# A change to a kernel

A Trainium2 kernel in raw Bass. Each change is traced through the code before it is run; then its result is given, and at the end why.

## The inputs

From the reference program:

~~~python
kernel_name = 'mk_gps_d1_gnn_r32_a1e355'
~~~

The reference program's inputs, by name, type and shape:

~~~text
x: float32 [3125, 256]
src: int32 [50000]
dst: int32 [50000]
edge_weight: float32 [50000]
L0_gnn_W: float32 [512, 256]
L0_gnn_b: float32 [256]
L0_mix_w_qkv: float32 [768, 256, 5]
L0_mix_bn_gamma: float32 [768]
L0_mix_bn_beta: float32 [768]
L0_mix_w_dw: float32 [768, 1, 5]
L0_mix_w_pw: float32 [768, 32, 1]
L0_mix_w_res: float32 [256, 512, 1]
L0_mix_b_res: float32 [256]
L0_ffn_Wr: float32 [256, 8]
L0_ffn_br: float32 [8]
L0_ffn_ln_g: float32 [8, 256]
L0_ffn_ln_b: float32 [8, 256]
L0_ffn_W1: float32 [8, 256, 1024]
L0_ffn_b1: float32 [8, 1024]
L0_ffn_W2: float32 [8, 1024, 256]
L0_ffn_b2: float32 [8, 256]
~~~

## The kernel

This version passes the check below. Parts that the changes do not touch are left out, as marked.

~~~python
from contextlib import ExitStack
import numpy as np
import concourse.bass as bass
from concourse import mybir
ALU = mybir.AluOpType
ACT = mybir.ActivationFunctionType
AX = mybir.AxisListType.X
F32 = mybir.dt.float32
BF16 = mybir.dt.bfloat16
F16 = mybir.dt.float16
I32 = mybir.dt.int32
ds = bass.ds
N, C, E = 3125, 256, 50000
T = 125
NT = N // T
EC = E // T
KC = 20
NK = EC // KC
GE = 8
GCOL = 3
NQ = GCOL * GE
NF = 6
EG = 128 // GE
KG = (KC * T + NT * (GE - 1)) // GE
assert NK * KC == EC and KG <= GCOL * 128
EB = (NK * KG + NT * (EG - 1)) // EG
BQ = 111
assert EB <= 4 * BQ
SPARE = 4 * BQ * EG
MID = float(KG * GE // 2)
Q3 = 768
OC = Q3 // 128
NG = 16
TC = 500
NE, H = 8, 1024
TB = (2 * N + NE * 127) // 128
ZW = C + NE
LC = 5
ROUND = 12582912.0
CEIL = 127.0 / 128 - 0.5 + 1.0 / 256
FLOOR = -0.5 + 1.0 / 256
SR = 8
YPRE = 18
GP = 2
G0 = GP * OC * 7
G1 = G0 + 18
GT = 32
SEG = NT + 3
def up(n):
    return (n - 1.0) / n - 0.5 + 0.5 / n
def down(n):
    return -0.5 + 0.5 / n
LN_EPS = 1e-5
MAXNORM = float(np.float32(1.0 - 1e-5))
REACH = float(np.arctanh(np.float64(MAXNORM)))
MIN_NORM = 1e-15
ATT_EPS = 1e-15
GR = 15
def need(eng, sem, count):
    if isinstance(count, int) and count <= 0:
        return
    eng.wait_ge(sem, count)
def over(eng, count, ring, body, ahead=0, peel=1):
    last = (count - ahead) // ring
    for t in range(min(peel * ring, count)):
        body(t, t % ring, t // ring)
    if last > peel:
        with eng.Fori(peel, last) as i:
            for s in range(ring):
                body(i * ring + s, s, i)
    for t in range(max(peel, last) * ring, count):
        body(t, t % ring, t // ring)
def mark(seg):
    return G1 + (EB - GT - G1) * seg // SEG
def build(nc, io):
    with ExitStack() as ctx:
        def sb(name, shape, dt=F32):
            return ctx.enter_context(nc.sbuf_tensor(name, shape, dt))
        def sem(name):
            return ctx.enter_context(nc.semaphore(name))
        A = sb("arena_a", [128, OC * N])
        CC = sb("arena_c", [128, NT * C + 2 * N + GR * C])
        D = sb("arena_d", [128, 4 * H])
        ED = sb("arena_e", [128, 4 * H])
        X = sb("x", [128, NT, C])
# ... lines 86 to 90 left out
        bn = sb("bn", [128, 50 * OC])
        def cutter(area):
            at = [0]
            def cut(n, dt=F32):
                a = area[:, at[0]:at[0] + n]
                at[0] += n
                return a if dt == F32 else a.bitcast(dt)
            return cut
        HC = A[:, :].rearrange("p (j n) -> p j n", j=OC)
        W1 = A[:, 0:NE * 2 * H].rearrange("p (e k h) -> p e k h", e=NE, k=2)
        b2s = A[0:3, NE * 2 * H:NE * 2 * H + NE * C // 2].bitcast(BF16).rearrange("p (e c) -> p e c", e=NE)
        ACC = CC[0:T, 0:NT * C].rearrange("p (t c) -> p t c", t=NT)
        S = CC[:, NT * C:NT * C + 2 * N]
        HT = S.rearrange("p (k n) -> p k n", k=2)
        R = CC[:, NT * C + 2 * N:]
        ring = R.rearrange("p (g c) -> p g c", g=GR)
        W2 = CC[:, 0:NE * 8 * C].rearrange("p (e k c) -> p e k c", e=NE, k=8)
        cut = cutter(small)
        iota, ident, tri, ones = [cut(128) for _ in range(4)]
# ... lines 110 to 127 left out
        cut = cutter(A)
        hotq = [cut(NQ * KC // 2, BF16)[0:T, :].rearrange("p (q c) -> p q c", c=KC) for _ in range(2)]
        hotf = [cut(NF * NQ * KC // 2, BF16)[0:T, :].rearrange("p (n c) -> p n c", c=KC) for _ in range(2)]
        cut = cutter(A[:, 15000:])
# ... lines 132 to 136 left out
        cut = cutter(A[:, 15000:])
        prod = [cut(1000, F16)[0:T, :].rearrange("p (t c) -> p t c", c=EC) for _ in range(2)]
        cut = cutter(A[:, 15000:])
        hotp = [cut(64 * KC, BF16)[0:T, :].rearrange("p (n c) -> p n c", c=KC) for _ in range(2)]
        hb = [cut(C)[0:T, :] for _ in range(2)]
        ybuf = [cut(C)[0:T, :] for _ in range(2)]
        cut = cutter(ED)
        field = cut(NF * EC // 2, BF16)[0:T, :].rearrange("p (f c) -> p f c", f=NF)
        iota_c = cut(128 * KC // 2, BF16)[0:T, :].rearrange("p (n c) -> p n c", c=KC)
# ... lines 146 to 148 left out
        didx = cut(NK * GCOL, I32)
        tile_row = cut(BQ, I32)
        cut = cutter(ED)
        recs_raw = cut(4 * 128 * NF // 2, BF16)[0:BQ, :].rearrange("p (q e f) -> p q e f", q=4, f=NF)
        wcols = cut(4 * BQ)
        gix = cut(4 * BQ, I32)
        rowb = cut(2 * BQ, BF16)
        cut = cutter(ED)
        hot = [cut(T * 4, BF16).rearrange("p (n c) -> p n c", c=8) for _ in range(2)]
        cut = cutter(ED[:, 2646:])
        sel = [cut(T) for _ in range(SR)]
        sel_f = ED[:, 2646:2646 + 4 * BQ]
        cut = cutter(R)
        tile_b = cut(EC // 2, BF16)[0:T, :]
        bits_a, bits_b = [cut(EC, I32)[0:T, :] for _ in range(2)]
        gcmp = cut(NK * GCOL * NT).rearrange("p (k g t) -> p k g t", k=NK, g=GCOL)
        ecmp = cut(4 * NT)[0:BQ, :].rearrange("p (q t) -> p q t", q=4)
        etile = cut(4)[0:BQ, :]
        epack = cut(1)[0:BQ, :]
        etile_i = cut(1, I32)[0:BQ, :]
        assert 4 * 64 + EC // 2 + 2 * EC + NK * GCOL * NT + 4 * NT + 6 <= GR * C
        cut = cutter(R[:, GR * C - 256:])
        ident_b, tri_b, ones_b = [cut(64, BF16) for _ in range(3)]
        ident_h = cut(64, F16)
        cut = cutter(R)
# ... lines 174 to 176 left out
        cut = cutter(D)
# ... lines 178 to 182 left out
        gtile, nblk, bcum = [cut(NT) for _ in range(3)]
        cut = cutter(D)
        wq = cut(2 * Q3).rearrange("p (k c) -> p k c", k=2)
        bd = cut(OC * 128).rearrange("p (j c) -> p j c", j=OC)
        wres = cut(4 * C).rearrange("p (k c) -> p k c", k=4)
        bres = cut(C)[0:T, :]
        iota_g = D[:, 4096 - T * 4:4096].bitcast(BF16).rearrange("p (n c) -> p n c", c=8)
        cut = cutter(D)
        oT = [cut(500).rearrange("p (k n) -> p k n", k=4) for _ in range(2)]
        osq = cut(512)[0:T, :]
        cut = cutter(bn)
        dw, gamma, beta, bna, bnb, bnt = [cut(OC) for _ in range(6)]
        bst = cut(42 * OC).rearrange("p (j i k) -> p j i k", j=OC, i=7)
        bmv = cut(2 * OC).rearrange("p (j k) -> p j k", j=OC)
        cut = cutter(S)
        ab = [cut(2 * Q3)[0:T, :] for _ in range(2)]
        den = [cut(512)[0:T, :] for _ in range(2)]
# ... lines 200 to 203 left out
        cut = cutter(D)
        bhi, bmid, blo = [cut(C // 2, BF16)[0:NE, :] for _ in range(3)]
        zT = [cut(2 * T).rearrange("p (k n) -> p k n", k=2) for _ in range(2)]
        cut = cutter(D)
        lists = [cut(2 * LC * 64, BF16)[0:T, :].rearrange("p (i n) -> p i n", i=2 * LC) for _ in range(2)]
        owner = [cut(3 * LC * TB, BF16)[0:T, :].rearrange("p (i f b) -> p i f b", i=2 * LC, f=3) for _ in range(2)]
        cut = cutter(D)
# ... lines 211 to 214 left out
        cut = cutter(A[:, NE * (2 * H + C // 2):])
        xeT = [cut(2 * 128).rearrange("p (k n) -> p k n", k=2) for _ in range(2)]
        ysb = [cut(C) for _ in range(2)]
        cut = cutter(ED)
# ... lines 219 to 228 left out
        cut = cutter(bn)
# ... lines 230 to 235 left out
        ps = ctx.enter_context(nc.psum_tensor("ps", [128, 8, 512], F32))
# ... lines 237 to 242 left out
        pool_c = sem("pool_c")
# ... lines 244 to 256 left out
        e_scat, e_tr, e_rec = sem("edge_scattered"), sem("edge_transposed"), sem("edge_records")
# ... lines 258 to 264 left out
        p_h, p_s, a_h, a_s, a_root = sem("mix_h"), sem("mix_s"), sem("mix_h_out"), sem("mix_s_out"), sem("mix_root")
        v_eps, a_den, v_at = sem("mix_eps"), sem("mix_den"), sem("mix_attention")
        p_tr, a_oT, a_sq, p_ft, a_out = sem("mix_tr"), sem("mix_oT"), sem("mix_sq"), sem("mix_ft"), sem("mix_out")
        recs_in = sem("recs_in")
        gix_ready = sem("gix_ready")
        gth = [sem(f"gathered{k}") for k in range(GR)]
        hot_ready, selm, g_mm, g_acc = sem("selection_hot"), sem("selection_ready"), sem("g_mm"), sem("g_acc")
        n_v = sem("node_v")
        z_ready, z_tr, z_T, z_lg = sem("z_ready"), sem("z_tr"), sem("z_T"), sem("z_lg")
        routed, prefixed = sem("routed"), sem("prefixed")
        tok_slots = sem("token_slots_ready")
        zb_ready, z_put, z_out, g_ready, g_out = sem("z_bias_ready"), sem("z_scaled"), sem("z_stored"), sem("gates_ready"), sem("gates_stored")
        base_out = sem("out_base_stored")
# ... lines 278 to 286 left out
        def _(sp):
# ... lines 288 to 323 left out
            sp.dma_start(recs_raw.rearrange("p q e f -> p q (e f)"),
                         io["rec_d"][0:SPARE, :].rearrange("(q p g) n -> p q (g n)", q=4, p=BQ)).then_inc(recs_in, 16)
            sp.wait_ge(mixed, 1)
            for e in range(NE):
# ... lines 328 to 346 left out
        def _(pool):
            P = nc.gpsimd
            count = [0]
            def chain(ins):
                count[0] += 1
                ins.then_inc(pool_step, 1)
                pool.wait_ge(pool_step, count[0])
            P.iota(iota, [[1, 128]], base=0, channel_multiplier=0, allow_small_or_imprecise_dtypes=True).then_inc(pool_c, 1)
            P.iota(pcol, [[0, 1]], base=0, channel_multiplier=1, allow_small_or_imprecise_dtypes=True).then_inc(pool_c, 1)
            P.memset(zero, 0.0).then_inc(zeroed, 1)
            P.iota(jcol, [[1, 4]], base=0, channel_multiplier=4, allow_small_or_imprecise_dtypes=True).then_inc(pool_c, 1)
            P.iota(lval, [[128, GCOL]], base=0, channel_multiplier=1, allow_small_or_imprecise_dtypes=True).then_inc(pool_c, 1)
            P.iota(spare.rearrange("p k g -> p (k g)"), [[128, NK * GCOL]], base=SPARE, channel_multiplier=1,
                   allow_small_or_imprecise_dtypes=True).then_inc(pool_c, 1)
            P.iota(iota_c, [[1, 128], [0, KC]], base=0, channel_multiplier=0, allow_small_or_imprecise_dtypes=True).then_inc(pool_c, 1)
            P.iota(iota_g, [[1, T], [0, 8]], base=0, channel_multiplier=0, allow_small_or_imprecise_dtypes=True).then_inc(pool_c, 1)
            pool.wait_ge(ld_edges, 32)
            pool.wait_ge(e_bits, 2)
            P.tensor_copy(field[:, 1, :], bits_a)
            P.tensor_copy(field[:, 0, :], bits_b)
            chain(P.tensor_copy(field[:, 3, :], w_e))
            chain(P.tensor_tensor(w_e, w_e, field[:, 3, :], ALU.subtract))
            chain(P.tensor_copy(field[:, 4, :], w_e))
            P.tensor_tensor(field[:, 5, :], w_e, field[:, 4, :], ALU.subtract).then_inc(e_field, 1)
            kt = "p (k t) -> p k t"
            gfirst_k = gfirst.rearrange(kt, k=NK)
            koff_k, delta_k = koff.rearrange(kt, k=NK), delta.rearrange(kt, k=NK)
            ng_k, gcum2_k = [a.rearrange("p (t k) -> p k t", t=NT) for a in (ng, gcum2)]
            pool.wait_ge(e_groups, 1)
            pool.wait_ge(pool_c, 7)
            chain(P.tensor_tensor(delta_k, gcum2_k, ng_k, ALU.subtract))
            chain(P.tensor_tensor(delta_k, delta_k, gfirst_k, ALU.subtract))
            pool.wait_ge(e_small, 1)
            chain(P.tensor_tensor(delta_k, delta_k, nblk.unsqueeze(1).to_broadcast([128, NK, NT]), ALU.add))
            P.tensor_copy(koff_k[:, :, 0:1], delta_k[:, :, 0:1])
            chain(P.tensor_tensor(koff_k[:, :, 1:NT], delta_k[:, :, 1:NT], delta_k[:, :, 0:NT - 1], ALU.subtract))
# ... lines 383 to 385 left out
            chain(last)
            P.tensor_tensor(gcmp, gcmp, koff_k.unsqueeze(2).to_broadcast([128, NK, GCOL, NT]), ALU.mult).then_inc(e_offs, 1)
            pool.wait_ge(e_first, 1)
            l3 = lval.unsqueeze(1).to_broadcast([128, NK, GCOL])
# ... lines 390 to 410 left out
            for k in range(2):
                pool.wait_ge(y_out[k], 16 * len(range(k, NT, 2)))
            pool.wait_ge(gix_ready, 1)
            for b in range(EB):
                need(pool, g_mm, b - GR + 1)
                pool.indirect_dma_start(ring[:, b % GR, :], None, io["y_d"],
                                        bass.IndirectOffsetOnAxis(gix[:, b:b + 1], 0)).then_inc(gth[b % GR], 16)
            pool.wait_ge(l_idx, 1)
            pool.wait_ge(z_out, 16 * (NT // 5))
            pool.wait_ge(g_out, 16)
            def fetch_tokens(b):
                need(pool, m_xt, b - 3)
                need(pool, m_wc, b - 3)
                pool.indirect_dma_start(xsb[b % 4], None, io["z_d"],
                                        bass.IndirectOffsetOnAxis(fetch[:, b:b + 1], 0)).then_inc(xs_in[b % 4], 16)
# ... lines 426 to 428 left out
            for b in range(TB):
# ... lines 430 to 433 left out
                pool.indirect_dma_start(io["out"], bass.IndirectOffsetOnAxis(home[:, b:b + 1], 0), ysb[b % 2], None,
                                        compute_op=ALU.add, oob_is_err=True).then_inc(added, 16)
            pool.wait_ge(added, 16 * TB)
        @block.tensor
        def _(pe):
# ... lines 439 to 443 left out
            nc.tensor.matmul(ps[0:T, 1, 0:NT * NK], tri_b[0:T, 0:T], tot_b, start=True, stop=True)
            nc.tensor.matmul(ps[:, 2, 0:NT * NK], ones_b[0:T, :], tot_b, start=True, stop=True).then_inc(e_pre, 1)
            pe.wait_ge(ld_g, 48)
            def turn(t):
                pe.wait_ge(hb_ready, t + 1)
                need(pe, tp_evac, t - 1)
                for k in range(2):
                    mm = nc.tensor.transpose(ps[:, 4 - 2 * (t % 2), 128 * k:128 * k + T],
                                             hb[t % 2][:, 128 * k:128 * k + 128], ident[0:T, 0:T])
                mm.then_inc(tp_done, 1)
            def nodes(t):
                pe.wait_ge(tp_evac, t + 1)
                need(pe, y_ready, t - 2)
                need(pe, acc_ready, t - 2)
                for k in range(2):
                    mm = nc.tensor.matmul(ps[0:T, 5 + t % 3, :], HT[:, k, T * t:T * t + T], gnn2[:, k, :], start=(k == 0), stop=(k == 1))
                mm.then_inc(y_mm, 1)
            def sum_slots(u):
                pe.wait_ge(e_prod, u + 1)
                for t in range(5):
                    mm = nc.tensor.matmul(ps[0:T, 3, 0:EC], ident_h[0:T, 0:T], prod[u % 2][:, t, :], start=(u == 0 and t == 0),
                                          stop=(u == 4 and t == 4))
                mm.then_inc(e_slot, 1)
# ... lines 467 to 491 left out
            mm.then_inc(e_tr, 1)
            pe.wait_ge(e_rec, 3)
            pe.wait_ge(y_ready, NT)
            pe.wait_ge(acc_ready, NT)
            def sum_edges(b):
                pe.wait_ge(gth[b % GR], 16 * (b // GR + 1))
                pe.wait_ge(selm, b + 1)
                need(pe, g_acc, b - 1)
                nc.tensor.matmul(ps[0:T, 6 + b % 2, 0:C], sel[b % SR], ring[:, b % GR, :],
                                 start=True, stop=True).then_inc(g_mm, 1)
            pe.wait_ge(ld_w, 16 * 11)
            def project(n):
                i, j = n // OC, n % OC
                w = min(TC, N - i * TC)
                need(pe, qk_act, n - OC + 1)
                for k in range(2):
                    mm = nc.tensor.matmul(ps[:, j, 0:w], wq[:, k, 128 * j:128 * j + 128], HT[:, k, i * TC:i * TC + w],
                                          start=(k == 0), stop=(k == 1))
                mm.then_inc(qk_mm, 1)
# ... lines 511 to 516 left out
            def channel_rows(t):
                pe.wait_ge(hc_ready, OC)
                pe.wait_ge(qk_act, OC * 7)
                need(pe, a_h, t)
                for j in range(OC):
                    mm = nc.tensor.transpose(psf[0:T, 128 * j:128 * j + 128], HC[:, j, T * t:T * t + T], ident)
                mm.then_inc(p_h, 1)
            def channel_sums(t):
                pe.wait_ge(bd_ready, 1)
                need(pe, a_s, t)
                for j in range(OC):
                    mm = nc.tensor.matmul(psf[0:T, 1024 + 128 * j:1152 + 128 * j], HC[:, j, T * t:T * t + T], bd[:, j, :],
                                          start=True, stop=True)
                mm.then_inc(p_s, 1)
            def mix_transpose(t):
                pe.wait_ge(v_at, 5 * (t + 1))
                need(pe, a_oT, t)
                for k in range(4):
                    mm = nc.tensor.transpose(ps[:, 4, 128 * k:128 * k + T], o[t % 2][:, 128 * k:128 * k + 128], ident[0:T, 0:T])
                mm.then_inc(p_tr, 1)
            def mix_out(t):
                pe.wait_ge(a_oT, t + 1)
                need(pe, a_out, t)
                for k in range(4):
                    mm = nc.tensor.matmul(ps[0:T, 5, 0:C], oT[t % 2][:, k, :], wres[:, k, :],
                                          start=(k == 0), stop=(k == 3))
                mm.then_inc(p_ft, 1)
# ... lines 544 to 562 left out
            for b in range(EB - GT, EB):
                sum_edges(b)
            pe.wait_ge(g_acc, EB)
            def logits(t, s):
                need(pe, z_T, t + 1)
                for k in range(2):
                    mm = nc.tensor.matmul(ps[0:T, 7, ds(t * NE, NE)], zT[s][:, k, :], Wr[:, k, :], start=(k == 0), stop=(k == 1))
                mm.then_inc(z_lg, 1)
            def token_transposes(t, s, r):
                need(pe, z_ready, t + 1)
                need(pe, z_T, t - 1)
                for k in range(2):
                    mm = nc.tensor.transpose(ps[:, s % 2, 128 * k:128 * k + T], xb[s][:, 128 * k:128 * k + 128], ident[0:T, 0:T])
                mm.then_inc(z_tr, 1)
                if not isinstance(t, int) or t >= 1:
                    logits(t - 1, 1 - s % 2)
# ... lines 579 to 581 left out
            nc.tensor.matmul(ps[0:T, 0, 0:200], tri[0:T, 0:T], msum, start=True, stop=True)
            nc.tensor.matmul(ps[0:T, 1, 0:200], ones[0:T, 0:T], msum, start=True, stop=True).then_inc(prefixed, 1)
            for g in range(NT // LC):
                pe.wait_ge(l_hot, g + 1)
# ... lines 586 to 596 left out
            def ex_x(b, s, r):
                pe.wait_ge(xs_in[s], 16 * (r + 1))
                need(pe, m_xe, 2 * b)
                for k in range(2):
                    mm = nc.tensor.transpose(ps[:, 6, 128 * k:128 * k + 128], xsb[s][:, 128 * k:128 * k + 128], ident)
                mm.then_inc(m_xt, 1)
            def ex_1(b, s):
                need(pe, m_xe, 2 * (b + 1))
                need(pe, m_w1, b + 1)
                need(pe, m_ge, b - 1)
                for j in range(8):
                    for k in range(2):
                        mm = nc.tensor.matmul(psf[:, 1024 * s + 128 * j:1024 * s + 128 * j + 128],
                                              W1b[s][:, k, 128 * j:128 * j + 128], xeT[s][:, k, :],
                                              start=(k == 0), stop=(k == 1))
                mm.then_inc(m_g1, 1)
            def ex_2(b, s, e):
                need(pe, m_ge, b + 1)
                need(pe, m_y, b - 1)
                out = ps[:, 4 + s, 0:C]
                nc.tensor.matmul(out, ones3[0:3, :], b2s[:, ds(e, 1), :], start=True, stop=False)
                for k in range(8):
                    mm = nc.tensor.matmul(out, gel[s][:, 128 * k:128 * k + 128], W2[:, ds(e, 1), k, :], start=False, stop=(k == 7))
                mm.then_inc(m_g2, 1)
            def expert_of(b):
                return pe.value_load(expert_row[0:1, ds(b, 1)], min_val=0, max_val=NE - 1)
            ex_x(0, 0, 0)
            def experts(b, s, r):
                ex_1(b, s % 2)
                if not isinstance(b, int) or b + 1 < TB:
                    ex_x(b + 1, (s + 1) % 4, r + (s + 1) // 4)
                if not isinstance(b, int) or b >= 1:
                    ex_2(b - 1, (s + 1) % 2, expert_of(b - 1))
# ... lines 630 to 632 left out
        def _(act):
# ... lines 634 to 636 left out
            act.wait_ge(e_mem, 1)
            nc.scalar.activation(rank, member, ACT.Copy).then_inc(e_cast, 1)
            act.wait_ge(row_in, 1)
            nc.scalar.activation(nrm, tmpa, ACT.Sqrt).then_inc(row_out, 1)
# ... lines 641 to 646 left out
            def make_h(t):
                need(act, tp_done, t - 1)
                nc.scalar.activation(hb[t % 2], X[0:T, t, :], ACT.Identity, bias=hbias[:, t:t + 1],
                                     scale=scl[:, t:t + 1]).then_inc(hb_ready, 1)
            def turn_out(t):
                act.wait_ge(tp_done, t + 1)
                nc.scalar.activation(HT[:, :, T * t:T * t + T],
                                     ps[:, 4 - 2 * (t % 2), 0:256].rearrange("p (k n) -> p k n", k=2)[:, :, 0:T],
                                     ACT.Copy).then_inc(tp_evac, 1)
            def nodes_out(t):
                act.wait_ge(y_mm, t + 1)
                need(act, y_out[t % 2], 16 * (t // 2))
                nc.scalar.activation(ybuf[t % 2], ps[0:T, 5 + t % 3, C:2 * C], ACT.Copy, scale=rs1[:, t:t + 1]).then_inc(y_ready, 1)
                nc.scalar.activation(ACC[:, t, :], ps[0:T, 5 + t % 3, 0:C], ACT.Copy, scale=rs1[:, t:t + 1]).then_inc(acc_ready, 1)
            make_h(0)
            make_h(1)
# ... lines 663 to 667 left out
            def stage_out(k):
                act.wait_ge(e_mm, k + 1)
                act.wait_ge(e_dest, 1)
                nc.scalar.activation(stage[:, k, :, :].rearrange("p g (e f) -> p f (g e)", f=NF),
                                     ps[:, k % 2, 0:NF * NQ].rearrange("p (f q) -> p f q", f=NF), ACT.Copy).then_inc(e_stage, 1)
            for k in range(NK):
                stage_out(k)
                t = YPRE + k
                if t + 2 < NT:
                    make_h(t + 2)
                if t + 1 < NT:
                    turn_out(t + 1)
                if t < NT:
                    nodes_out(t)
            act.wait_ge(gix_ready, 1)
            act.wait_ge(e_rec, 3)
            def select(b):
                if b >= EB:
                    return
                act.wait_ge(hot_ready, b // 8 + 1)
                need(act, g_mm, b - SR + 1)
                nc.scalar.activation(sel[b % SR], hot[b // 8 % 2][:, :, b % 8], ACT.Copy, scale=wcols[:, b:b + 1]).then_inc(selm, 1)
            def project_out(n):
                i, j = n // OC, n % OC
                w = min(TC, N - i * TC)
                act.wait_ge(qk_mm, n + 1)
                nc.scalar.activation(HC[:, j, i * TC:i * TC + w], ps[:, j, 0:w], ACT.Copy).then_inc(qk_act, 1)
            AH = 6
            for b in range(AH):
                select(b)
            for n in range(7 * OC):
                project_out(n)
                for b in range(GP * n, GP * n + GP):
                    select(b + AH)
            act.wait_ge(row_in, 4)
            nc.scalar.activation(bnt, bnt, ACT.Sqrt).then_inc(row_out, 1)
            act.wait_ge(bn_ready, 1)
            for j in range(OC):
                nc.scalar.activation(HC[:, j, :], HC[:, j, :], ACT.Relu, bias=bnb[:, j:j + 1],
                                     scale=bna[:, j:j + 1]).then_inc(hc_ready, 1)
                for b in range(G0 + 3 * j, G0 + 3 * j + 3):
                    select(b + AH)
            def rows_out(t):
                act.wait_ge(p_h, t + 1)
                need(act, v_at, 5 * (t - 1))
                h = psf[0:T, 0:Q3]
                nc.scalar.activation(ab[t % 2][:, 0:Q3], h, ACT.Copy)
                need(act, a_s, t)
                nc.scalar.activation(squares, h, ACT.Square, accum_out=sq_h[:, t:t + 1]).then_inc(a_h, 1)
            def sums_out(t):
                act.wait_ge(p_s, t + 1)
                s2 = psf[0:T, 1024:1024 + Q3]
                v_out = ab[t % 2][:, Q3:].rearrange("p (g c) -> p g c", g=8)
                v_in = s2.rearrange("p (g c) -> p g c", g=8)
                nc.scalar.activation(v_out[:, :, 0:64], v_in[:, :, 0:64], ACT.Relu)
                nc.scalar.activation(v_out[:, :, 64:96], v_in[:, :, 64:96], ACT.Copy)
                act.wait_ge(a_h, t + 1)
                nc.scalar.activation(squares, s2, ACT.Square, accum_out=sq_s[:, t:t + 1]).then_inc(a_s, 1)
                act.wait_ge(a_s, t + 1)
                nc.scalar.activation(root[:, t:t + 1], sq_h[:, t:t + 1], ACT.Sqrt, bias=sq_s[:, t:t + 1]).then_inc(a_root, 1)
            def denominators(t):
                act.wait_ge(v_eps, t + 1)
                nc.scalar.activation(den[t % 2].rearrange("p (g c) -> p g c", g=NG),
                                     ab[t % 2].rearrange("p (g c) -> p g c", g=NG)[:, :, 64:96], ACT.Identity,
                                     bias=epsc[:, t:t + 1]).then_inc(a_den, 1)
            def mix_copy(t):
                act.wait_ge(p_tr, t + 1)
                need(act, p_ft, t - 1)
                nc.scalar.activation(oT[t % 2], ps[:, 4, :].rearrange("p (k n) -> p k n", k=4)[:, :, 0:T], ACT.Copy).then_inc(a_oT, 1)
                need(act, a_sq, t)
                nc.scalar.activation(osq, o[t % 2], ACT.Square, accum_out=o2[:, t:t + 1]).then_inc(a_sq, 1)
            def mix_store(t):
                act.wait_ge(p_ft, t + 1)
                nc.scalar.activation(HC[0:T, 0:4, T * t:T * t + C // 4],
                                     ps[0:T, 5, 0:C].rearrange("p (q c) -> p q c", q=4), ACT.Copy).then_inc(a_out, 1)
            for s in range(SEG):
                lo, hi = mark(s), mark(s + 1)
                cut4 = [lo + (hi - lo) * q // 4 for q in range(5)]
                if 1 <= s < NT + 1:
                    denominators(s - 1)
                for b in range(cut4[0], cut4[1]):
                    select(b + AH)
                if s < NT:
                    rows_out(s)
                for b in range(cut4[1], cut4[2]):
                    select(b + AH)
                if s < NT:
                    sums_out(s)
                for b in range(cut4[2], cut4[3]):
                    select(b + AH)
                if 2 <= s < NT + 2:
                    mix_copy(s - 2)
                for b in range(cut4[3], cut4[4]):
                    select(b + AH)
                if s >= 3:
                    mix_store(s - 3)
            act.wait_ge(a_sq, NT)
            nc.scalar.activation(tmpa, o2, ACT.Sqrt).then_inc(row_out, 1)
            for t in range(NT):
                if t % 2 == 1:
                    select(EB - GT + t // 2 + AH)
                act.wait_ge(ft_ready, t + 1)
                need(act, f2_ready, t - 1)
                nc.scalar.activation(junk[t % 2].rearrange("p (q c) -> p q c", q=4), HC[0:T, 0:4, T * t:T * t + C // 4], ACT.Square,
                                     accum_out=f2[:, t:t + 1]).then_inc(f2_ready, 1)
            act.wait_ge(f2_ready, NT)
            nc.scalar.activation(tmpa, f2, ACT.Sqrt).then_inc(row_out, 1)
            act.wait_ge(row_in, 5)
            nc.scalar.activation(tmpb, tmpa, ACT.Tanh).then_inc(row_out, 1)
            for b in range(EB - GT + NT // 2 + AH, EB):
                select(b)
            act.wait_ge(row_in, 6)
            nc.scalar.activation(tmpb, tmpa, ACT.Sqrt).then_inc(row_out, 1)
            act.wait_ge(row_in, 7)
            nc.scalar.activation(tmpb, tmpa, ACT.Sqrt).then_inc(row_out, 1)
            def z_copy(t, s, r):
                need(act, z_tr, t + 1)
                need(act, z_lg, t - 1)
                act.sem_inc(act_go, 1)
                nc.scalar.activation(zT[s % 2], ps[:, s % 2, 0:256].rearrange("p (k n) -> p k n", k=2)[:, :, 0:T], ACT.Copy).then_inc(z_T, 1)
            over(act, NT, 4, z_copy)
            act.wait_ge(zb_ready, 1)
            act.wait_ge(base_out, 16 * (NT // 5))
            act.wait_ge(z_ready, NT)
            for t in range(NT):
                nc.scalar.activation(X[0:T, t, :], X[0:T, t, :], ACT.Identity, bias=zbias[:, t:t + 1],
                                     scale=rz[:, t:t + 1]).then_inc(z_put, 1)
            act.wait_ge(row_in, 8)
            nc.scalar.activation(e21, e21, ACT.Exp).then_inc(row_out, 1)
            for g in range(NT // LC):
                act.wait_ge(l_hot, g + 1)
                nc.scalar.activation(owner[g % 2][:, :, 1, :], owner[g % 2][:, :, 0, :], ACT.Copy, scale=pone[0:T, :]).then_inc(l_own, 1)
            def gelu(b, s, r):
                need(act, m_g1, b + 1)
                need(act, m_gb, 3 * (b + 1))
                need(act, m_g2, b - 1)
                for j in range(8):
                    ins = nc.scalar.activation(gel[s % 2][:, 128 * j:128 * j + 128],
                                               psf[:, 1024 * (s % 2) + 128 * j:1024 * (s % 2) + 128 * j + 128], ACT.Gelu,
                                               bias=b1c[s % 2][:, j:j + 1])
                ins.then_inc(m_ge, 1)
                if not isinstance(b, int) or b >= 1:
                    y_copy(b - 1, (s + 3) % 4)
            def y_copy(b, s):
                need(act, m_g2, b + 1)
                need(act, m_wc, b + 1)
                need(act, added, 16 * (b - 1))
                nc.scalar.activation(ysb[s % 2], ps[:, 4 + s % 2, 0:C], ACT.Copy, scale=wcol[:, s:s + 1]).then_inc(m_y, 1)
            over(act, TB, 4, gelu)
            y_copy(TB - 1, (TB - 1) % 4)
        @block.vector
        def _(v):
            V = nc.vector
            count = [0]
            def chain(ins):
                count[0] += 1
                ins.then_inc(dve_step, 1)
                v.wait_ge(dve_step, count[0])
            V.memset(ones, 1.0)
            V.memset(ones3, 1.0)
            V.memset(ones_b, 1.0)
            v.wait_ge(pool_c, 2)
            V.tensor_scalar(tri, iota, pcol, None, ALU.is_gt)
            V.tensor_scalar(tri_b, iota, pcol, None, ALU.is_gt)
# ... lines 832 to 858 left out
            def layer_aggr():
                chain(V.tensor_tensor(tmpa, stats[:, :, 2], stats[:, :, 5], ALU.add))
                V.tensor_tensor(mean_, stats[:, :, 1], stats[:, :, 4], ALU.add)
                chain(V.tensor_tensor(tmpb, stats[:, :, 1], stats[:, :, 4], ALU.subtract))
                chain(V.scalar_tensor_tensor(tmpb, tmpb, 0.25, tmpb, ALU.mult, ALU.mult))
                chain(V.tensor_scalar(mean_, mean_, 0.5, None, ALU.mult))
                chain(V.scalar_tensor_tensor(var_, tmpa, 1.0 / C, tmpb, ALU.mult, ALU.add))
# ... lines 866 to 933 left out
            v.wait_ge(e_field, 2)
            for u in range(5):
                need(v, e_slot, u - 1)
                V.scalar_tensor_tensor(prod[u % 2].rearrange("p t c -> p (t c)"), rank_f[:, 5 * EC * u:5 * EC * (u + 1)], -MID,
                                       member_f[:, 5 * EC * u:5 * EC * (u + 1)], ALU.add, ALU.mult).then_inc(e_prod, 1)
            nb = BQ
            v.wait_ge(pool_c, 7)
            chain(V.tensor_tensor(ecmp, jcol[0:nb, :].unsqueeze(2).to_broadcast([nb, 4, NT]),
                                  bcum[0:nb, :].unsqueeze(1).to_broadcast([nb, 4, NT]), ALU.is_ge))
            chain(V.tensor_reduce(etile, ecmp, AX, ALU.add))
            chain(V.tensor_scalar(etile, etile, NT - 1.0, None, ALU.min))
            chain(V.tensor_copy(epack, etile[:, 3:4]))
            for q in (2, 1):
# ... lines 947 to 959 left out
            for k in range(NK):
                cols = slice(KC * k, KC * k + KC)
                h = k % 2
                need(v, e_mm, k - 1)
                V.tensor_tensor(hotp[h], e_p[:, cols].unsqueeze(1).to_broadcast([T, 128, KC]), iota_c, ALU.is_equal)
                chain(V.tensor_tensor(hotq[h], e_q[:, cols].unsqueeze(1).to_broadcast([T, NQ, KC]), iota_c[:, 0:NQ, :], ALU.is_equal))
                V.tensor_tensor(hotf[h].rearrange("p (f q) c -> p f q c", f=NF), hotq[h].unsqueeze(1).to_broadcast([T, NF, NQ, KC]),
                                field[:, :, cols].unsqueeze(2).to_broadcast([T, NF, NQ, KC]), ALU.mult).then_inc(e_hot, 1)
            v.wait_ge(ld_w, 16 * 11)
            v.wait_ge(ld_bd, 64)
            for j in range(OC):
                ins = V.tensor_scalar(bd[:, j, :], bd[:, j, :], dw[:, j:j + 1], None, ALU.mult)
            ins.then_inc(bd_ready, 1)
            v.wait_ge(e_tr, 1)
            psb = psf[:, 0:NF * 256].bitcast(BF16).rearrange("p (f q n) -> p f q n", f=NF, q=4)[:, :, :, 0:BQ]
            w4, row4, gix4 = [a.rearrange("p (q n) -> p q n", q=4) for a in (wcols, rowb, gix)]
            high4 = sel_f.rearrange("p (q n) -> p q n", q=4)
            V.tensor_copy(row4, psb[:, 2, :, :])
            V.tensor_copy(high4, psb[:, 0, :, :])
            chain(V.tensor_copy(w4, psb[:, 3, :, :]))
            V.tensor_tensor(gix4, high4, psb[:, 1, :, :], ALU.add).then_inc(gix_ready, 1)
            chain(V.tensor_tensor(w4, w4, psb[:, 4, :, :], ALU.add))
            chain(V.tensor_tensor(w4, w4, psb[:, 5, :, :], ALU.add))
            v.wait_ge(gix_ready, 1)
            v.sem_inc(e_rec, 3)
            def hots(n):
                if 8 * n >= EB:
                    return
                need(v, selm, min(8 * (n - 1), EB))
                V.tensor_tensor(hot[n % 2], rowb[:, 8 * n:8 * n + 8].unsqueeze(1).to_broadcast([128, T, 8]), iota_g,
                                ALU.is_equal).then_inc(hot_ready, 1)
            hots(0)
            hots(1)
            v.wait_ge(tile_row_in, 16)
            v.wait_ge(acc_init, NT)
            packed = [0]
            def add_sums(b):
                if b % 4 == 0:
                    packed[0] = v.value_load(tile_row[0:1, b // 4:b // 4 + 1], min_val=0, max_val=32 ** 4 - 1)
                t = nc.s_assert_within((packed[0] >> 5 * (b % 4)) & 31, 0, NT - 1,
                                       skip_runtime_bounds_check_because="each digit is clipped to NT - 1")
                v.wait_ge(g_mm, b + 1)
                need(v, g_acc, b)
                part = ACC[:, ds(t, 1), :].rearrange("p a c -> p (a c)")
                V.tensor_tensor(part, part, ps[0:T, 6 + b % 2, 0:C], ALU.add).then_inc(g_acc, 1)
                if b % 8 == 7:
                    hots(b // 8 + 2)
            def project_stats(n):
                i, j = n // OC, n % OC
                w = min(TC, N - i * TC)
                v.wait_ge(qk_act, n + 1)
                V.bn_stats(bst[:, j, i, :], HC[:, j, i * TC:i * TC + w]).then_inc(qk_dve, 1)
            for n in range(7 * OC):
                if n >= 1:
                    project_stats(n - 1)
                for b in range(GP * n, GP * n + GP):
                    add_sums(b)
            project_stats(7 * OC - 1)
# ... lines 1018 to 1029 left out
            def shrink(t):
                v.wait_ge(a_root, t + 1)
                V.tensor_scalar(epsc[:, t:t + 1], root[:, t:t + 1], ATT_EPS / REACH, ATT_EPS, ALU.mult, ALU.max).then_inc(v_eps, 1)
            def grouped(a):
                return a.rearrange("p (g c) -> p g c", g=NG)
            def key_sums(t):
                v.wait_ge(a_s, t + 1)
                need(v, v_at, 5 * t)
                V.tensor_reduce(ksum, grouped(ab[t % 2])[:, :, 32:64], AX, ALU.add).then_inc(v_at, 1)
            def inverses(t):
                v.wait_ge(a_den, t + 1)
                V.reciprocal(rden, den[t % 2]).then_inc(v_at, 1)
            def values(t):
                v.wait_ge(v_at, 5 * t + 2)
                V.tensor_tensor(grouped(vr), grouped(rden), grouped(ab[t % 2])[:, :, 64:96], ALU.mult).then_inc(v_at, 1)
            def queries(t):
                v.wait_ge(v_at, 5 * t + 3)
                V.tensor_tensor(grouped(rden), grouped(vr), grouped(ab[t % 2])[:, :, 0:32], ALU.mult).then_inc(v_at, 1)
            def products(t):
                v.wait_ge(v_at, 5 * t + 4)
                need(v, p_tr, t - 1)
                need(v, a_sq, t - 1)
                V.tensor_tensor(grouped(o[t % 2]), grouped(rden), ksum.unsqueeze(2).to_broadcast([T, NG, 32]), ALU.mult).then_inc(v_at, 1)
            for s in range(SEG):
                lo, hi = mark(s), mark(s + 1)
# ... lines 1055 to 1110 left out
            for b in range(done + 1 + NT // 2, EB):
                add_sums(b)
            v.wait_ge(g_acc, EB)
            v.wait_ge(b_in, 16)
            chain(V.tensor_copy(bhi, b2f))
# ... lines 1116 to 1135 left out
            def normalise2(t, s, r):
                need(v, z_tr, t - 3)
                V.tensor_scalar(xb[s], X[0:T, ds(t, 1), :].rearrange("p a c -> p (a c)"), mean_[:, ds(t, 1)],
                                rstd[:, ds(t, 1)], ALU.subtract, ALU.mult).then_inc(z_ready, 1)
# ... lines 1140 to 1143 left out
            eidx = iota[0:T, 0:NE].unsqueeze(1).to_broadcast([T, NT, NE])
            def best(values, m, idx, hot):
                chain(V.tensor_reduce(m, values, AX, ALU.max))
                chain(V.tensor_tensor(t1, values, m.unsqueeze(2).to_broadcast([T, NT, NE]), ALU.is_equal))
                chain(V.tensor_scalar(t1, t1, -100.0, 100.0, ALU.mult, ALU.add))
                chain(V.tensor_tensor(t1, t1, eidx, ALU.add))
                chain(V.tensor_reduce(idx, t1, AX, ALU.min))
                chain(V.tensor_tensor(hot, eidx, idx.unsqueeze(2).to_broadcast([T, NT, NE]), ALU.is_equal))
# ... lines 1152 to 1188 left out
            def slot_lists(g):
                n, o = 2 * LC, 2 * LC * g
                need(v, l_mm, g - 1)
                V.tensor_tensor(lists[g % 2], slot_p[:, o:o + n].unsqueeze(2).to_broadcast([T, n, 128]),
                                iota[0:T, :].unsqueeze(1).to_broadcast([T, n, 128]), ALU.is_equal)
                own = owner[g % 2][:, :, 0, :]
                V.tensor_tensor(own, slot_q[:, o:o + n].unsqueeze(2).to_broadcast([T, n, TB]),
                                iota[0:T, 0:TB].unsqueeze(1).to_broadcast([T, n, TB]), ALU.is_equal).then_inc(l_hot, 1)
            def slot_tiles(g):
                v.wait_ge(l_hot, g + 1)
                V.tensor_tensor(owner[g % 2][:, :, 2, :].rearrange("p (t c) b -> p t c b", c=2),
                                owner[g % 2][:, :, 0, :].rearrange("p (t c) b -> p t c b", c=2),
                                iota[0:T, LC * g:LC * g + LC].unsqueeze(2).unsqueeze(3).to_broadcast([T, LC, 2, TB]),
                                ALU.mult).then_inc(l_tile, 1)
# ... lines 1203 to 1237 left out
            def expert_v(b, s, r):
                if not isinstance(b, int) or b + 1 < TB:
                    expert_in(b + 1, (s + 1) % 4)
            over(v, TB, 4, expert_v, ahead=1)
INPUTS = ["x", "src", "dst", "edge_weight", "gnn_W", "gnn_b", "w_qT", "bn_gamma", "bn_beta", "w_dw", "w_pwT",
          "w_resT", "b_res", "Wr", "br", "ln_gT", "ln_bT", "W1", "b1T", "W2", "b2"]
def kernel(x, src, dst, edge_weight, L0_gnn_W, L0_gnn_b, L0_mix_w_qkv, L0_mix_bn_gamma, L0_mix_bn_beta,
# ... lines 1245 to 1248 left out
    def by_chunk(a):
        return np.asarray(a).reshape(OC, 128).T
# ... lines 1251 to 1257 left out
    for name, value in zip(INPUTS, values):
        a = np.ascontiguousarray(value)
        arrays["in_" + name] = a
        io[name] = nc.dram_tensor("in_" + name, a.shape, mybir.dt.from_np(a.dtype), kind="ExternalInput").ap()
    io["out"] = nc.dram_tensor("out", (N + 128, C), F32, kind="ExternalOutput").ap()
    io["y_d"] = nc.dram_tensor("y_d", (N, C), F32, kind="Internal").ap()
    io["rec_d"] = nc.dram_tensor("rec_d", (SPARE + NK * GCOL * 128, GE * NF), BF16, kind="Internal").ap()
    io["z_d"] = nc.dram_tensor("z_d", (N, ZW), F32, kind="Internal").ap()
# ... lines 1266 to 1268 left out
~~~

## The check

Each version is built for the chip and then run in the instruction-level simulator with its race detector on. The run must end, and the outputs must be finite and agree with the reference within bounds. A version can fail by a data race, a semaphore race, a deadlock, NaN or inf, wrong values, a read of memory that it has not written, or a refusal by the build. The simulator fills memory that was never written with NaN and refuses most reads of bytes that still belong to an earlier tile. The race detector takes semaphore waits and drains, with what follows from them, as order. Queue order serves between TensorE's matmuls and transposes, except in the row-tile case below; on another engine it does not order a compute instruction's write after an earlier compute instruction's read, whatever the distance. It also counts as data races, when nothing orders them, two engines on one PSUM bank and 32-partition quadrant, reads included; two matmuls from different row tiles of one tiling mode into one bank and quadrant; and two Pool instructions in which different Q7 cores both read or both write the same 16 partitions, the cores being counted from each operand's start partition. A wait on an engine's compute instruction covers its earlier compute instructions. Most reads of SBUF or PSUM bytes last written under another tensor's name are refused, padding included.

## Change 1, to the kernel above

~~~diff
--- before.py
+++ after.py
@@ -40,6 +40,7 @@
 CEIL = 127.0 / 128 - 0.5 + 1.0 / 256
 FLOOR = -0.5 + 1.0 / 256
 SR = 8
+AH = 6
 YPRE = 18
 GP = 2
 G0 = GP * OC * 7
@@ -152,12 +153,10 @@
         recs_raw = cut(4 * 128 * NF // 2, BF16)[0:BQ, :].rearrange("p (q e f) -> p q e f", q=4, f=NF)
         wcols = cut(4 * BQ)
         gix = cut(4 * BQ, I32)
-        rowb = cut(2 * BQ, BF16)
-        cut = cutter(ED)
-        hot = [cut(T * 4, BF16).rearrange("p (n c) -> p n c", c=8) for _ in range(2)]
-        cut = cutter(ED[:, 2646:])
+        rowf = cut(4 * BQ)
+        cut = cutter(ED[:, 2868:])
         sel = [cut(T) for _ in range(SR)]
-        sel_f = ED[:, 2646:2646 + 4 * BQ]
+        sel_f = ED[:, 2868:2868 + 4 * BQ]
         cut = cutter(R)
         tile_b = cut(EC // 2, BF16)[0:T, :]
         bits_a, bits_b = [cut(EC, I32)[0:T, :] for _ in range(2)]
@@ -186,7 +185,6 @@
         bd = cut(OC * 128).rearrange("p (j c) -> p j c", j=OC)
         wres = cut(4 * C).rearrange("p (k c) -> p k c", k=4)
         bres = cut(C)[0:T, :]
-        iota_g = D[:, 4096 - T * 4:4096].bitcast(BF16).rearrange("p (n c) -> p n c", c=8)
         cut = cutter(D)
         oT = [cut(500).rearrange("p (k n) -> p k n", k=4) for _ in range(2)]
         osq = cut(512)[0:T, :]
@@ -268,7 +266,7 @@
         recs_in = sem("recs_in")
         gix_ready = sem("gix_ready")
         gth = [sem(f"gathered{k}") for k in range(GR)]
-        hot_ready, selm, g_mm, g_acc = sem("selection_hot"), sem("selection_ready"), sem("g_mm"), sem("g_acc")
+        selm, g_mm, g_acc = sem("selection_ready"), sem("g_mm"), sem("g_acc")
         n_v = sem("node_v")
         z_ready, z_tr, z_T, z_lg = sem("z_ready"), sem("z_tr"), sem("z_T"), sem("z_lg")
         routed, prefixed = sem("routed"), sem("prefixed")
@@ -359,7 +357,6 @@
             P.iota(spare.rearrange("p k g -> p (k g)"), [[128, NK * GCOL]], base=SPARE, channel_multiplier=1,
                    allow_small_or_imprecise_dtypes=True).then_inc(pool_c, 1)
             P.iota(iota_c, [[1, 128], [0, KC]], base=0, channel_multiplier=0, allow_small_or_imprecise_dtypes=True).then_inc(pool_c, 1)
-            P.iota(iota_g, [[1, T], [0, 8]], base=0, channel_multiplier=0, allow_small_or_imprecise_dtypes=True).then_inc(pool_c, 1)
             pool.wait_ge(ld_edges, 32)
             pool.wait_ge(e_bits, 2)
             P.tensor_copy(field[:, 1, :], bits_a)
@@ -679,34 +676,19 @@
                     turn_out(t + 1)
                 if t < NT:
                     nodes_out(t)
-            act.wait_ge(gix_ready, 1)
-            act.wait_ge(e_rec, 3)
-            def select(b):
-                if b >= EB:
-                    return
-                act.wait_ge(hot_ready, b // 8 + 1)
-                need(act, g_mm, b - SR + 1)
-                nc.scalar.activation(sel[b % SR], hot[b // 8 % 2][:, :, b % 8], ACT.Copy, scale=wcols[:, b:b + 1]).then_inc(selm, 1)
             def project_out(n):
                 i, j = n // OC, n % OC
                 w = min(TC, N - i * TC)
                 act.wait_ge(qk_mm, n + 1)
                 nc.scalar.activation(HC[:, j, i * TC:i * TC + w], ps[:, j, 0:w], ACT.Copy).then_inc(qk_act, 1)
-            AH = 6
-            for b in range(AH):
-                select(b)
             for n in range(7 * OC):
                 project_out(n)
-                for b in range(GP * n, GP * n + GP):
-                    select(b + AH)
             act.wait_ge(row_in, 4)
             nc.scalar.activation(bnt, bnt, ACT.Sqrt).then_inc(row_out, 1)
             act.wait_ge(bn_ready, 1)
             for j in range(OC):
                 nc.scalar.activation(HC[:, j, :], HC[:, j, :], ACT.Relu, bias=bnb[:, j:j + 1],
                                      scale=bna[:, j:j + 1]).then_inc(hc_ready, 1)
-                for b in range(G0 + 3 * j, G0 + 3 * j + 3):
-                    select(b + AH)
             def rows_out(t):
                 act.wait_ge(p_h, t + 1)
                 need(act, v_at, 5 * (t - 1))
@@ -741,31 +723,19 @@
                 nc.scalar.activation(HC[0:T, 0:4, T * t:T * t + C // 4],
                                      ps[0:T, 5, 0:C].rearrange("p (q c) -> p q c", q=4), ACT.Copy).then_inc(a_out, 1)
             for s in range(SEG):
-                lo, hi = mark(s), mark(s + 1)
-                cut4 = [lo + (hi - lo) * q // 4 for q in range(5)]
                 if 1 <= s < NT + 1:
                     denominators(s - 1)
-                for b in range(cut4[0], cut4[1]):
-                    select(b + AH)
                 if s < NT:
                     rows_out(s)
-                for b in range(cut4[1], cut4[2]):
-                    select(b + AH)
                 if s < NT:
                     sums_out(s)
-                for b in range(cut4[2], cut4[3]):
-                    select(b + AH)
                 if 2 <= s < NT + 2:
                     mix_copy(s - 2)
-                for b in range(cut4[3], cut4[4]):
-                    select(b + AH)
                 if s >= 3:
                     mix_store(s - 3)
             act.wait_ge(a_sq, NT)
             nc.scalar.activation(tmpa, o2, ACT.Sqrt).then_inc(row_out, 1)
             for t in range(NT):
-                if t % 2 == 1:
-                    select(EB - GT + t // 2 + AH)
                 act.wait_ge(ft_ready, t + 1)
                 need(act, f2_ready, t - 1)
                 nc.scalar.activation(junk[t % 2].rearrange("p (q c) -> p q c", q=4), HC[0:T, 0:4, T * t:T * t + C // 4], ACT.Square,
@@ -774,8 +744,6 @@
             nc.scalar.activation(tmpa, f2, ACT.Sqrt).then_inc(row_out, 1)
             act.wait_ge(row_in, 5)
             nc.scalar.activation(tmpb, tmpa, ACT.Tanh).then_inc(row_out, 1)
-            for b in range(EB - GT + NT // 2 + AH, EB):
-                select(b)
             act.wait_ge(row_in, 6)
             nc.scalar.activation(tmpb, tmpa, ACT.Sqrt).then_inc(row_out, 1)
             act.wait_ge(row_in, 7)
@@ -972,7 +940,7 @@
             ins.then_inc(bd_ready, 1)
             v.wait_ge(e_tr, 1)
             psb = psf[:, 0:NF * 256].bitcast(BF16).rearrange("p (f q n) -> p f q n", f=NF, q=4)[:, :, :, 0:BQ]
-            w4, row4, gix4 = [a.rearrange("p (q n) -> p q n", q=4) for a in (wcols, rowb, gix)]
+            w4, row4, gix4 = [a.rearrange("p (q n) -> p q n", q=4) for a in (wcols, rowf, gix)]
             high4 = sel_f.rearrange("p (q n) -> p q n", q=4)
             V.tensor_copy(row4, psb[:, 2, :, :])
             V.tensor_copy(high4, psb[:, 0, :, :])
@@ -982,14 +950,14 @@
             chain(V.tensor_tensor(w4, w4, psb[:, 5, :, :], ALU.add))
             v.wait_ge(gix_ready, 1)
             v.sem_inc(e_rec, 3)
-            def hots(n):
-                if 8 * n >= EB:
+            def select(b):
+                if b >= EB:
                     return
-                need(v, selm, min(8 * (n - 1), EB))
-                V.tensor_tensor(hot[n % 2], rowb[:, 8 * n:8 * n + 8].unsqueeze(1).to_broadcast([128, T, 8]), iota_g,
-                                ALU.is_equal).then_inc(hot_ready, 1)
-            hots(0)
-            hots(1)
+                need(v, g_mm, b - SR + 1)
+                V.tensor_scalar(sel[b % SR], iota[:, 0:T], rowf[:, b:b + 1], wcols[:, b:b + 1], ALU.is_equal, ALU.mult).then_inc(selm, 1)
+            v.wait_ge(e_rec, 3)
+            for b in range(AH):
+                select(b)
             v.wait_ge(tile_row_in, 16)
             v.wait_ge(acc_init, NT)
             packed = [0]
@@ -1002,8 +970,7 @@
                 need(v, g_acc, b)
                 part = ACC[:, ds(t, 1), :].rearrange("p a c -> p (a c)")
                 V.tensor_tensor(part, part, ps[0:T, 6 + b % 2, 0:C], ALU.add).then_inc(g_acc, 1)
-                if b % 8 == 7:
-                    hots(b // 8 + 2)
+                select(b + AH)
             def project_stats(n):
                 i, j = n // OC, n % OC
                 w = min(TC, N - i * TC)
~~~

### Trace

1. The diff, hunk by hunk.
 - Constants: `AH = 6` becomes a module constant.
 - Layout: `rowb` (222 words, BF16) becomes `rowf` (444 words, F32); both `hot` buffers go; `sel` and `sel_f` start at ED word 2868 instead of 2646.
 - D: the `iota_g` view (words 3596 to 4096) goes.
 - Semaphores: `hot_ready` goes.
 - Pool: the instruction `P.iota(iota_g, ...).then_inc(pool_c, 1)` goes.
 - Scalar queue: `select`, its two opening waits and every call go.
 - Vector queue: `row4` now lands in `rowf`; `hots` becomes `select(b)`, a `tensor_scalar` that compares and multiplies, with `need(v, g_mm, b - SR + 1)` and `selm` incremented there; `v.wait_ge(e_rec, 3)` and six selects are added; `select(b + AH)` ends each `add_sums`.

2. Layout of ED. `recs_raw` takes 4*128*6/2 = 1536 words, `wcols` ends at 1980, `gix` at 2424, `rowf` at 2868. `sel` takes 8*125 = 1000 words and ends at 3868; `sel_f` ends at 3312. ED has 4096 words. Could `sel` now reach `tile_row`, which the sums read to the end? `field` takes 1200 words and `iota_c` 1280, giving 2480. The definitions in between are left out; if they hold only `stage`, with 20*144/2 = 1440 words, `didx` begins at 3920 and `tile_row` at 3980, ending at 4091. That reading keeps 3868 below both. The left-out lines prevent a full proof, but nothing printed shows an overlap.

3. Are the new operands legal? `V.tensor_scalar(sel[b % SR], iota[:, 0:T], rowf[:, b:b + 1], wcols[:, b:b + 1], ALU.is_equal, ALU.mult)` has one SBUF tensor input [128, 125] F32 and two [P, 1] scalars. The Trainium skill on scalar operands requires two such scalars to share a dtype; both are F32. The output is F32 in SBUF and the partitions all start at 0. This closes.

4. Who writes `rowf` before the first select? `V.tensor_copy(row4, psb[:, 2, :, :])` fills columns 0 to 443 on 128 partitions. The later `chain(V.tensor_copy(w4, ...))` waits on a newer Vector instruction and so covers it. EB: KG = (2500 + 175)//8 = 334, and EB = (20*334 + 375)//16 = 7055//16 = 440, so column 439 is the last read. `wcols` is finished by two chained adds. `sel_f` shares bytes with `sel[0]` to `sel[3]`: its reader is the `gix4` add, and `v.wait_ge(gix_ready, 1)` stands before the selects. Ordered.

5. The sel ring by hand. First trips: selects 0 to 5 need `g_mm` at most -2, so none waits. `add_sums(0)` waits `g_mm` 1, then `select(6)` needs -1. `add_sums(1)` leads to `select(7)` with need 0; `add_sums(2)` leads to `select(8)` in slot 0, need `g_mm` 1. Middle: after `add_sums(200)`, `select(206)` takes slot 6 and needs 199, while `g_mm` 201 was already awaited; the slot's previous reader was matmul 198. Last: `add_sums(433)` makes select 439; from b = 434 the guard `b >= EB` returns. The tensor queue's `pe.wait_ge(selm, b + 1)` stays at most six ahead of the sums. No cycle appears here.

6. Removed waits on the Scalar queue: `gix_ready` 1, `e_rec` 3, `hot_ready`, and `g_mm` waits inside select. Does `project_out` write HC too soon over the hot buffers in A? It waits for `qk_mm`, whose matmuls follow `pe.wait_ge(e_rec, 3)` on the tensor queue, and `e_rec` is incremented after the Vector engine has drained the record work. The hot buffers in A are thus past their use before any HC write. This is covered by the remaining chain.

7. Removed Vector wait: `need(v, selm, min(8 * (n - 1), EB))` guarded the `hot` buffers only, which are gone. `e_rec` receives its 3 from `v.sem_inc(e_rec, 3)` just above the new wait, so that wait passes if reached.

8. Removed Pool instruction. Does any wait count it? The increments of `pool_c`, in the Pool block from its first line, are:
 - before: `iota` 1, `pcol` 2, `jcol` 3, `lval` 4, `spare` 5, `iota_c` 6, `iota_g` 7; the `zero` memset increments `zeroed`, not `pool_c`.
 - after: the list stops at `iota_c`, value 6.
 The waits are `v.wait_ge(pool_c, 2)`, which 6 satisfies, then `pool.wait_ge(pool_c, 7)` after `e_groups`, and `v.wait_ge(pool_c, 7)` before `ecmp`. Neither 7 is touched by any hunk.

9. Could a seventh increment come from elsewhere? The Pool block is printed without a gap from `P.iota(iota, ...)` to `pool.wait_ge(pool_c, 7)`. After the iotas, the increments in between go to `pool_step` through `chain`, or to `e_field`; `pool_step` is a different semaphore. Anything later on the Pool queue sits behind the wait. No printed line of another engine increments `pool_c`, and the earlier total of exactly 7 matched the waits in full. An increment in a left-out line of another block would be needed to rescue it; nothing printed suggests one.

10. Following the failure. Pool passes `pool.wait_ge(e_groups, 1)`, arrives at `pool.wait_ge(pool_c, 7)` with the semaphore at 6 and stops. It never executes `chain(P.tensor_tensor(delta_k, gcum2_k, ng_k, ALU.subtract))`, so `e_offs` is never incremented, and the later record scatter and the gathers never start. The Vector queue, after its five `prod` instructions, stops at its own `v.wait_ge(pool_c, 7)`. The tensor queue is later left waiting for `e_hot`, which that Vector queue was to give. All of this is independent of timing.

11. Remaining places. Removing the D view frees words and adds none. The new selects, the `sel` ring and the `rowf` reads all lie far behind the Vector wait on 7, so whatever they might do is never reached. The early part of the kernel up to the stall is otherwise unchanged, except for the missing iota, whose only reader was `hots`. A race there has no new access to arise from.

12. Weighing. The selection rewrite is consistent in slots, counts and operands. The certain fault is the count: six increments against two waits for seven, met before any new instruction runs. The forecast is a deadlock, with Pool and Vector waiting for ever on `pool_c`. The residual doubt is an unseen increment of `pool_c` in left-out lines.

Verdict before the run: it deadlocks (chance of passing: 3 in 100).

### Result

The version deadlocked.

~~~text
DeadlockException: Deadlock detected!
simulate(): machine quiescent with 54 timeline(s) still parked — deadlock:
  core 0 I-109: parked on SemWait { wait: SyncWait { sync_type: semaphore, id: 146, ant_name: Some("etile_ready"), wait_mode: sem_ge_imm, wait_value: Some(1), wait_reg: None }, receive_overhead_ns: 0 }
  core 0 I-205: parked on SemWait { wait: SyncWait { sync_type: semaphore, id: 113, ant_name: Some("pool_c"), wait_mode: sem_ge_imm, wait_value: Some(7), wait_reg: None }, receive_overhead_ns: 35 }
  core 0 I-2993: parked on SemWait { wait: SyncWait { sync_type: semaphore, id: 140, ant_name: Some("edge_hot"), wait_mode: sem_ge_imm, wait_value: Some(1), wait_reg: None }, receive_overhead_ns: 29 }
[cut]
~~~

## Trying a fix

Step 8 found this fault: with `iota_g` gone, `pool_c` ends at 6. The message's I-205 is parked on `pool_c` 7; `edge_hot` 1 and likely `etile_ready` 1 wait behind it. The message is cut. Both printed waits for 7 must ask for 6.

~~~diff
--- before.py
+++ after.py
@@ -371,5 +371,5 @@
             ng_k, gcum2_k = [a.rearrange("p (t k) -> p k t", t=NT) for a in (ng, gcum2)]
             pool.wait_ge(e_groups, 1)
-            pool.wait_ge(pool_c, 7)
+            pool.wait_ge(pool_c, 6)
             chain(P.tensor_tensor(delta_k, gcum2_k, ng_k, ALU.subtract))
             chain(P.tensor_tensor(delta_k, delta_k, gfirst_k, ALU.subtract))
@@ -906,5 +906,5 @@
                                        member_f[:, 5 * EC * u:5 * EC * (u + 1)], ALU.add, ALU.mult).then_inc(e_prod, 1)
             nb = BQ
-            v.wait_ge(pool_c, 7)
+            v.wait_ge(pool_c, 6)
             chain(V.tensor_tensor(ecmp, jcol[0:nb, :].unsqueeze(2).to_broadcast([nb, 4, NT]),
                                   bcum[0:nb, :].unsqueeze(1).to_broadcast([nb, 4, NT]), ALU.is_ge))
~~~

Six increments now meet both waits, and the sixth belongs to `iota_c`, so every remaining constant is still covered. The run then reaches the new selects for the first time. Their slots, operands and `g_mm` counts hold on paper, and `sel` ends at word 3868, likely below `didx`. What remains is a left-out wait for 7, or an overlap or ordering in left-out lines that the stall hid. A pass is likely. Chance of passing: 88 in 100.

The patched version passed the check.

The run confirms that six increments meet both waits and that the new Vector selects pass; the patched version was not run on a chip. The patch cures the fault: each wait still covers all six remaining iotas, and it gives up no overlap and no part of the change. "must ask for 6" is too strong, since a seventh increment on another early Pool instruction would also do. That `sel` ends below `didx` rests on left-out lines.

## Why change 1 failed

The rule comes from the code: a `wait_ge` on a count passes only once the increments of its semaphore add up to at least that count. In the kernel before the change, the `iota_g` instruction supplied the last increment that the two waits asked for. A chip would hang too: the code leaves a semaphore wait unsatisfiable, which the Trainium skill on debugging hangs lists as a usual cause of a kernel hang. The chip case is not run.

The trace in hindsight. The forecast was right. Step 8 decided it by recounting `pool_c`, and step 10 followed the stall to the tensor queue's wait for `e_hot`, which agrees with the `edge_hot` line of the message. The message settles the doubt of steps 9 and 12 about an unseen increment: the wait for 7 stayed parked. Step 2 rested on a guess that the left-out lines hold only `stage`. The patched version keeps the new layout, `sel` ring and operands, and its pass supports steps 2 to 7 under the simulator only. The trace named no second fault, and the run of the patched version showed none.

To carry over. When a change deletes an instruction that carries a `then_inc`, recount that semaphore's increments and compare the total with every wait on it, including waits on other engines that no hunk touches.
